# A change to a kernel

A Trainium2 kernel in raw Bass. Each change is traced through the code before it is run; then its result is given, and at the end why.

## The inputs

From the reference program:

~~~python
kernel_name = 'mk_decoder_postln_d1_seqx_r8_0b9aef'
~~~

The reference program's inputs, by name, type and shape:

~~~text
x: float32 [16, 256, 128]
ctx_1024: float32 [16, 1601, 128]
L0_attn_Wr: float32 [128, 128]
L0_attn_Wk: float32 [128, 128]
L0_attn_Wv: float32 [128, 128]
L0_attn_Wo: float32 [128, 128]
L0_attn_decay: float32 [128]
L0_attn_ln_w: float32 [128]
L0_xattn_Wq: float32 [128, 1024]
L0_xattn_bq: float32 [1024]
L0_xattn_Wk: float32 [128, 1024]
L0_xattn_bk: float32 [1024]
L0_xattn_Wv: float32 [128, 1024]
L0_xattn_bv: float32 [1024]
L0_xattn_Wo: float32 [1024, 128]
L0_xattn_bo: float32 [128]
L0_ffn_Wr: float32 [128, 8]
L0_ffn_W1: float32 [8, 128, 512]
L0_ffn_W2: float32 [8, 512, 128]
~~~

## The kernel

This version passes the check below. Parts that the changes do not touch are left out, as marked.

~~~python
from contextlib import ExitStack
import concourse.bass as bass
from concourse import mybir
P = 128
F32 = mybir.dt.float32
F32R = mybir.dt.float32r
I32 = mybir.dt.int32
ALU = mybir.AluOpType
ACT = mybir.ActivationFunctionType
AX = mybir.AxisListType
HELD = 1
HELD_EXP = 4
class Chain:
    def __init__(self, eng, sem):
        self.eng, self.sem, self.base, self.steps = eng, sem, 0, 0
    def __call__(self, instruction):
        instruction.then_inc(self.sem, 1)
        self.steps += 1
        self.eng.wait_ge(self.sem, self.base + self.steps)
    def enter(self, turn, per_turn):
        self.start = self.base + self.steps
        self.base, self.steps, self.per_turn = self.start + turn * per_turn, 0, per_turn
    def leave(self, turns):
        assert self.steps == self.per_turn, (self.steps, self.per_turn)
        self.base, self.steps = self.start + turns * self.per_turn, 0
def decoder_layer(nc, x, ctx, Wr, Wk, Wv, Wo, decay, ln_w, xWq, xbq, xWk, xbk, xWv, xbv, xWo, xbo,
                  fWr, fW1, fW2, out):
    B, T, D = x.shape
    KEYS = ctx.shape[1]
    AD = xWq.shape[1]
    DH = 64
    H = AD // DH
    NJ = H // 2
    QT = T // P
    KT = -(-KEYS // P)
    KREM = KEYS - (KT - 1) * P
    NT = B * QT
    E = fWr.shape[1]
    F = fW1.shape[2]
    FC = F // P
    CAP = max(-(-B * T // E), 1)
    ST = CAP // P
    SLOTS = E * CAP
    AB = B // 2
    ATILES = 2 * QT
    AN = 2 * T
    SCALE = DH ** -0.5
    NG = NT // 4
    assert D == P and QT == 2 and H == 16 and CAP % P == 0 and B % 2 == 0 and ATILES == 4
    CH = (KEYS - 1) // 4
    assert 4 * CH + 1 == KEYS and CH % 2 == 0
    KEY0 = [0, CH, 2 * CH, 3 * CH]
    WID = [CH, CH, CH + 2, CH + 2]
    KPAD = KEYS + 1
    PART = [0, CH, 2 * CH, 3 * CH + 1, KEYS]
    xe_dram = nc.dram_tensor("slots_in", [SLOTS, D], F32, kind="Internal").ap()
    ye_dram = nc.dram_tensor("slots_out", [SLOTS + 1, D], F32, kind="Internal").ap()
    with ExitStack() as stack:
        def sb(name, shape, dt=F32):
            return stack.enter_context(nc.sbuf_tensor(name, shape, dt))
        def sem(name):
            return stack.enter_context(nc.semaphore(name))
        ps = stack.enter_context(nc.psum_tensor("ps", [P, 8, 512], F32))
# ... lines 64 to 100 left out
        x1T_all = sb("x1T_all", [P, B * T])
        r_all = sb("r_all", [P, B * NJ + 1, 2 * QT])
        prob_T = sb("prob_T", [P, 2, KT, T])
        region = prob_T[:, :, :, :].rearrange("p h k t -> p (h k t)")
        xT, th, ksb, y, ysq, t2 = (region[:, n * AN:(n + 1) * AN] for n in range(6))
        t1 = region[:, NT * P:NT * P + AN] if NT * P > 6 * AN else region[:, 6 * AN:7 * AN]
# ... lines 107 to 118 left out
        pad = sb("pad", [P, 4])
        ctx_raw = sb("ctx_raw", [P, KT, P])
        ctx_f = sb("ctx_f", [P, KEYS])
        ctx_hi = sb("ctx_hi", [P, KPAD], F32R)
# ... lines 123 to 128 left out
        q_lo = sb("q_lo", [P, 2, T], F32R)
        r_cur = sb("r_cur", [P, 1, 2 * QT])
        prob = sb("prob", [P, 2, KT * P])
        v_pair = sb("v_pair", [P, KT, P])
        mx = sb("mx", [P, 2, 4])
        nmx = sb("nmx", [P, 2])
# ... lines 135 to 137 left out
        rden = sb("rden", [P, 4])
        rspread = sb("rspread", [P, QT, P])
        rdT = sb("rdT", [P, QT, P])
        x2_rows = sb("x2_rows", [P, QT, P])
        heads_T = sb("heads_T", [P, NJ, T])
        logit = sb("logit", [P, NT, E])
# ... lines 144 to 226 left out
        rden_ok = sem("rden_ok")
        pv_ok = sem("pv_ok")
        rdT_ok = sem("rdT_ok")
        norm_ok = sem("norm_ok")
        y_ps = sem("y_ps")
        y_read = sem("y_read")
# ... lines 233 to 260 left out
        RING = (4, 5, 7)
        NRB = len(RING)
        K_CHUNKS = [list(range(4 * c, min(4 * c + 4, KT))) for c in range(-(-KT // 4))]
        NC = len(K_CHUNKS)
        assert NC == 4
        CHUNKS = ([("v", 0, c) for c in range(NC)] + [("t", 0, c) for c in range(NC - 1)] + [("q", 0, 0)] +
                  [("t", 0, NC - 1)] + [("t", u, c) for u in (1, 2, 3) for c in range(NC)])
        NRING = len(CHUNKS)
        assert NRING % NRB == 0
        AT = {key: i for i, key in enumerate(CHUNKS)}
        BY_ACT = {("v", 0): 1, ("t", 0): 1, ("t", 1): 2, ("t", 2): 2, ("t", 3): 2}
        OWNER = ["query" if kind == "q" else "act" if c < BY_ACT[kind, u] else "dve" for kind, u, c in CHUNKS]
        RING_ACT = OWNER.count("act")
        RING_DVE = OWNER.count("dve")
        RING_FULL = RING_ACT + RING_DVE
        def filled(i):
            return i + 1 - OWNER[:i + 1].count("query")
        QBANK = RING[AT[("q", 0, 0)] % NRB]
        def emptied(i):
            return OWNER[:i + 1].count("act"), OWNER[:i + 1].count("dve")
        C_IN = ctx.rearrange("b k d -> (b k) d")
        block = stack.enter_context(nc.Block())
        @block.sync
        def _(sp):
            for held in (f_out, g_out,):
                sp.sem_inc(held, HELD)
            def load(dst, src, loaded=weights_in):
                sp.dma_start(dst, src).then_inc(loaded, 16)
# ... lines 289 to 306 left out
            def load_tokens(i, dst, loaded):
                sp.dma_start(dst[:, :, :], x[bass.ds(i * 2, 2)].rearrange(
                    "b (t p) d -> p (b t) d", p=P)).then_inc(loaded, 16)
# ... lines 310 to 317 left out
            def load_context(b):
                sp.dma_start(ctx_raw[:, 0:KT - 1, :], C_IN[bass.ds(b * KEYS, (KT - 1) * P)].rearrange(
                    "(t p) d -> p t d", p=P)).then_inc(ctx_in, 16)
                sp.dma_start(ctx_raw[0:KREM, KT - 1, :],
                             C_IN[bass.ds(b * KEYS + (KT - 1) * P, KREM)]).then_inc(ctx_in, 16)
            load_context(0)
            with sp.Fori(1, B) as b:
                sp.wait_ge(ctx_tr, b * NC + HELD)
                load_context(b)
            sp.wait_ge(ctx_tr, B * NC + HELD)
            load_context(0)
            def load_weights(i, s):
                sp.dma_start(w1_sb[:, s, :], fW1[bass.ds(i * 2 + s, 1)].rearrange(
                    "o d f -> (o d) f")).then_inc(f_in[s], 16)
                sp.dma_start(w2_sb[:, s, :, :], fW2[bass.ds(i * 2 + s, 1)].rearrange(
                    "o (c p) d -> p (o c) d", p=P)).then_inc(f_in[s], 16)
            def load_slots(i, s):
                sp.dma_start(xe[:, s, :, :], xe_dram[bass.ds(i * (2 * CAP) + s * CAP, CAP)].rearrange(
                    "(t p) d -> p t d", p=P)).then_inc(f_in[s], 16)
            def store_outputs(i, s):
                sp.wait_ge(f_y_sb, i * 2 + s + 1 + HELD)
                sp.dma_start(ye_dram[bass.ds(i * (2 * CAP) + s * CAP, CAP)].rearrange(
                    "(t p) d -> p t d", p=P), ye[:, s, :, :]).then_inc(f_out, 16)
# ... lines 341 to 360 left out
        def _(pool):
# ... lines 362 to 375 left out
            nc.gpsimd.memset(wk_T[:, :, :, :], 0.0).then_inc(zero_parts, 1)
            own(nc.gpsimd.memset(v_pair[:, KT - 1, :], 0.0))
            own(nc.gpsimd.memset(prob[:, 0, :], 0.0))
            nc.gpsimd.memset(prob[:, 1, :], 0.0).then_inc(masks_ready, 1)
            pool.wait_ge(masks_ready, 4)
            def power(dst, src, ready, count, done):
                pool.wait_ge(ready, count)
                nc.gpsimd.tensor_tensor(dst, src, minus_half[:, 0:src.shape[-1]], ALU.pow).then_inc(done, 1)
# ... lines 384 to 388 left out
            def stage_tokens(b):
                pool.wait_ge(q_ps, b * NJ + HELD)
                nc.gpsimd.tensor_copy(x1T_cur[:, :], x1T_all[:, bass.ds(b * T, T)]).then_inc(x1T_staged, 1)
            def stage_pair(pair, j):
                pool.wait_ge(consts_ready, 1)
                pool.wait_ge(q_ps, pair + HELD)
                pool.wait_ge(q_f_ok, pair + HELD)
                nc.gpsimd.tensor_copy(m_cur[:, :, :], m_tab[:, bass.ds(j * 2, 2), :]).then_inc(m_staged, 1)
                nc.gpsimd.tensor_copy(qb_cur[:, :], qb_tab[:, bass.ds(j * 2, 2)]).then_inc(m_staged, 1)
            def finish_norm(b, n_batches):
                power(rstd[:, 0:QT], ve[:, 0:QT], b_var, n_batches, b_pow)
                pool.wait_ge(consts_ready, 1)
                pool.wait_ge(b_pow, n_batches)
                for qt in range(QT):
                    last = nc.gpsimd.tensor_scalar(x2_rows[:, qt, :], hrow[:, qt, :], mv[:, qt, 0:1],
                                                   rstd[:, qt:qt + 1], ALU.subtract, ALU.mult)
                last.then_inc(x2_rows_ok, 1)
                pool.wait_ge(x2_rows_ok, n_batches)
                nc.gpsimd.tensor_copy(x_all[:, bass.ds(b * QT, QT), :], x2_rows[:, :, :]).then_inc(x2_ok, 1)
            pool.wait_ge(a_x1T_kept, AB + HELD)
            stage_tokens(0)
# ... lines 410 to 437 left out
        def _(act):
            for held in (q_f_ok, a_x1T_kept, ring_act, f_relu,):
                act.sem_inc(held, HELD)
            act.sem_inc(exp_ok, HELD_EXP)
            copy = nc.scalar.copy
            act.wait_ge(tern_in, 16 * 6)
            nc.scalar.activation(dec[:, 0:1], decay_c[:, :], ACT.Exp, scale=-1.0).then_inc(decay_exp, 1)
            act.wait_ge(setup_tr, 1)
            copy(wq_T[:, :, :], ps[:, 1:3, :].rearrange("p a (b n) -> p (a b) n", n=P)).then_inc(setup_ev_act, 1)
            act.wait_ge(setup_tr, 3)
            copy(w_T[:, 0:3, :], ps[:, 0, 0:3 * P].rearrange("p (m n) -> p m n", m=3)).then_inc(setup_ev_act, 1)
            act.wait_ge(setup_mm, 1)
            nc.scalar.mul(m_tab[:, :, :], ps[:, 0:4, :].rearrange("p a (b n) -> p (a b) n", n=P), SCALE)\
                .then_inc(tables_act, 1)
            def tokens(i):
                act.wait_ge(a_xT_ps, i + 1 + HELD)
                copy(xT[:, :], ps[:, 0, :]).then_inc(a_xT, 1)
            def keys(i):
                act.wait_ge(a_rkv, i * 3 + 2)
                copy(ksb[:, :], ps[:, 2, :]).then_inc(a_gate, 1)
            def gate(i):
                act.wait_ge(a_rkv, i * 3 + 1)
                nc.scalar.activation(th[:, :], ps[:, 1, :], ACT.Tanh, scale=0.5).then_inc(a_gate, 1)
            def squares(i):
                act.wait_ge(a_y, i + 1)
                act.wait_ge(a_o, i * 2 + HELD)
                nc.scalar.activation(ysq[:, :], y[:, :], ACT.Square).then_inc(a_ysq, 1)
            def keep_x1T(i):
                act.wait_ge(a_x1T_ps, i + 1 + HELD)
                copy(x1Ts[:, :], ps[:, 6, :]).then_inc(a_x1T, 1)
                copy(x1T_all[:, bass.ds(i * AN, AN)], ps[:, 6, :]).then_inc(a_x1T_kept, 1)
            def step(i, first):
                tokens(i)
                act.wait_ge(a_kv, i)
                keys(i)
                squares(i - 1)
                gate(i)
                if not first:
                    keep_x1T(i - 2)
# ... lines 477 to 484 left out
            keep_x1T(AB - 1)
            def query_out(n_pairs):
                act.wait_ge(q_ps, n_pairs + HELD)
                nc.scalar.activation(q_f[:, 0, :], ps[:, QBANK, 0:T], ACT.Identity, bias=qb_cur[:, 0:1])
                nc.scalar.activation(q_f[:, 1, :], ps[:, QBANK, T:2 * T], ACT.Identity, bias=qb_cur[:, 1:2])\
                    .then_inc(q_f_ok, 1)
            def query_high(n_pairs):
                act.wait_ge(q_f_ok, n_pairs + HELD)
                copy(q_hi[:, :, :], q_f[:, :, :]).then_inc(q_hi_ok, 1)
            act.wait_ge(m_staged, 2)
            query_out(1)
            query_high(1)
            def context_high(n_batches):
                for c, tiles in enumerate(K_CHUNKS):
                    n = sum(P if k < KT - 1 else KREM for k in tiles)
                    k0 = tiles[0] * P
                    act.wait_ge(ctx_tr, n_batches * NC + c + 1 + HELD)
                    copy(ctx_hi[:, k0:k0 + n], ps[:, RING[c % NRB], 0:n]).then_inc(ctx_hi_ok, 1)
                    copy(ctx_f[:, k0:k0 + n], ps[:, RING[c % NRB], 0:n]).then_inc(ctx_f_ok, 1)
            context_high(0)
            with act.Fori(0, B) as b:
                with act.Fori(0, NJ) as j:
                    pair = b * NJ + j
                    def ring(key):
                        i = AT[key]
                        if OWNER[i] != "act":
                            return
                        kind, u, c = key
                        act.wait_ge(ring_full, pair * RING_FULL + filled(i))
                        src = ps[:, RING[i % NRB], :].rearrange("p (k n) -> p k n", n=P)
                        tiles = K_CHUNKS[c]
                        if kind == "v":
                            copy(v_pair[:, tiles[0]:tiles[-1] + 1, :], src[:, 0:len(tiles), :])\
                                .then_inc(ring_act, 1)
                        else:
                            copy(prob_T[:, u % 2, tiles[0]:tiles[-1] + 1, u // 2 * P:u // 2 * P + P],
                                 src[:, 0:len(tiles), :]).then_inc(ring_act, 1)
                    def exps(u):
                        act.wait_ge(row_max, pair * 4 + u + 1)
                        bias = nbias[:, u % 2:u % 2 + 1]
                        for c in range(4):
                            nc.scalar.activation(prob[:, u % 2, PART[c]:PART[c + 1]],
                                                 ps[:, c, PART[c] - KEY0[c]:PART[c + 1] - KEY0[c]], ACT.Exp,
                                                 bias=bias, accum_out=esum[:, u, c:c + 1]).then_inc(exp_ok, 1)
                    def spread(qt):
                        act.wait_ge(pv_ok, pair * 2 + qt + 1)
                        copy(rdT[:, qt, :], ps[:, 6, 2 * qt * P + P:2 * qt * P + 2 * P]).then_inc(rdT_ok, 1)
                    ring(("v", 0, 0))
                    exps(0)
                    for c in range(NC):
                        ring(("t", 0, c))
                    exps(1)
                    act.wait_ge(q_lo_ok, pair + 1 + HELD)
                    act.wait_ge(m_staged, pair * 2 + 4)
                    query_out(pair + 2)
                    for c in range(NC):
                        ring(("t", 1, c))
                    exps(2)
                    for c in range(NC):
                        ring(("t", 2, c))
                    exps(3)
                    spread(0)
                    for c in range(NC):
                        ring(("t", 3, c))
                    act.wait_ge(scores, pair * 16 + 16)
                    query_high(pair + 2)
                    spread(1)
                context_high(b + 1)
            with act.Fori(0, NG // 2) as i:
                for s in range(2):
                    act.wait_ge(c_tr, i * 2 + s + 1 + HELD)
                    copy(x2T[s], ps[:, s, :]).then_inc(c_xT, 1)
            act.wait_ge(c_lm, 1)
            nc.scalar.activation(ex[:, :, :], lm[:, :, :], ACT.Exp).then_inc(c_exp, 1)
            with act.Fori(0, E // 2) as i:
                for s in range(2):
                    act.wait_ge(f_tr, i * 2 + s + 1)
                    copy(xeT[:, s, :], ps[:, 0 + s, 0:CAP]).then_inc(f_xT, 1)
                    for f in range(FC):
                        act.wait_ge(f_h, i * (2 * FC) + s * FC + f + 1)
                        nc.scalar.activation(hT[:, s, f, :], ps[:, 2 + f, 0:CAP], ACT.Relu).then_inc(f_relu, 1)
        @block.vector
        def _(dve):
            for held in (a_h, q_lo_ok, ring_dve, norm_ok, y_read, c_logit_kept, f_y_sb, a_r,):
                dve.sem_inc(held, HELD)
            own = Chain(dve, dve_own)
            v = nc.vector
            dve.wait_ge(tern_in, 16 * 6)
            own(v.tensor_reduce(w_sum[:, :], w_rows[:, :, :], AX.X, ALU.add, apply_absolute_value=True))
            own(v.tensor_scalar(w_scale[:, :], w_sum[:, :], 1.0 / D, 1e-5, ALU.mult, ALU.max))
            own(v.tensor_scalar(w_half[:, :], w_scale[:, :], 0.5, None, ALU.mult))
            own(v.tensor_scalar(w_nhalf[:, :], w_scale[:, :], -0.5, None, ALU.mult))
            for m in range(4):
                own(v.tensor_scalar(w_tmp[:, m, :], w_rows[:, m, :], w_half[:, m:m + 1], None, ALU.is_gt))
                own(v.scalar_tensor_tensor(w_tern[:, m, :], w_rows[:, m, :], w_nhalf[:, m:m + 1],
                                           w_tmp[:, m, :], ALU.is_lt, ALU.subtract))
                own(v.scalar_tensor_tensor(w_tmp[:, m, :], w_tern[:, m, :], w_scale[:, m:m + 1],
                                           w_rows[:, m, :], ALU.mult, ALU.add))
                v.tensor_tensor(w_tern[:, m, :], w_rows[:, m, :], w_tmp[:, m, :], ALU.subtract)\
                    .then_inc(tern_ready, 1)
            dve.wait_ge(zero_parts, 1)
            dve.wait_ge(setup_tr, 2)
            v.tensor_copy(wk_T[0:64, 0, :, :], ps[0:64, 3:5, :].rearrange("p a (b n) -> p (a b) n", n=P))\
                .then_inc(setup_ev_dve, 1)
            v.tensor_copy(wk_T[64:P, 1, :, :], ps[64:P, 3:5, :].rearrange("p a (b n) -> p (a b) n", n=P))\
                .then_inc(setup_ev_dve, 1)
            dve.wait_ge(setup_tr, 3)
            dve.wait_ge(setup_ev_act, 2)
            v.tensor_scalar(w_T[:, 3, :], ps[:, 0, 3 * P:4 * P], lnw_c[:, :], None, ALU.mult)\
                .then_inc(setup_ev_dve, 1)
            own(v.memset(bk_m[:, :, :], 0.0))
# ... lines 596 to 620 left out
            def carry_wait(n=0):
                v.memset(pad[:, n:n + 1], 0.0)
            def moments(tiles):
                for t in range(tiles):
                    last = v.bn_stats(stats[:, t, :], hrow[:, t, :])
                own(last)
                carry_wait()
                for t in range(tiles):
                    last = v.bn_aggr(mv[:, t, :], stats[:, t, :])
                own(last)
            flat = lambda a: a[:, :, :].rearrange("p b t -> p (b t)")
            def key_value(i):
                dve.wait_ge(a_gate, i * 2 + 1)
                dve.wait_ge(a_rkv, i * 3 + 3)
                v.tensor_tensor(t1[:, :], ksb[:, :], ps[:, 3, :], ALU.mult).then_inc(a_kv, 1)
                dve.wait_ge(a_kv, i + 1)
                v.tensor_tensor(t2[:, :], t1[:, :], flat(inv_scale), ALU.mult).then_inc(a_kv2, 1)
            def state(i):
                dve.wait_ge(a_kv2, i + 1)
                own(v.tensor_tensor_scan(t1[:, :], flat(carry), t2[:, :], 0.0, ALU.mult, ALU.add))
                v.tensor_tensor(t2[:, :], t1[:, :], flat(half_scale), ALU.mult).then_inc(a_state, 1)
            def gated(i):
                dve.wait_ge(a_gate, i * 2 + 2)
                dve.wait_ge(a_state, i + 1)
                v.scalar_tensor_tensor(y[:, :], th[:, :], 1.0, t2[:, :], ALU.add, ALU.mult).then_inc(a_y, 1)
            def mean_square(i):
                dve.wait_ge(a_o, i * 2 + 2 + HELD)
                v.tensor_scalar(ms[:, :], ps[:, 5, 0:4], 1.0 / D, 1e-6, ALU.mult, ALU.add).then_inc(a_var, 1)
            def residual(i):
                dve.wait_ge(a_xres, i * 16 + 16)
                dve.wait_ge(a_pow, i * 2 + 1)
                for t in range(4):
                    last = v.scalar_tensor_tensor(hrow[:, t, :], ps[:, 4, t * P:t * P + P], rms[:, t:t + 1],
                                                  xres[:, t, :], ALU.mult, ALU.add)
                last.then_inc(a_h, 1)
                dve.wait_ge(a_h, i + 1 + HELD)
                moments(4)
                v.tensor_scalar(ve[:, :], mv[:, :, 1], 1e-5, None, ALU.add).then_inc(a_var, 1)
            def normed(i):
                dve.wait_ge(a_pow, i * 2 + 2)
                dve.wait_ge(a_x1_kept, i + HELD)
                dve.wait_ge(a_x1T_ps, i + HELD)
                for t in range(4):
                    last = v.tensor_scalar(x1s[:, t, :], hrow[:, t, :], mv[:, t, 0:1], rstd[:, t:t + 1],
                                           ALU.subtract, ALU.mult)
                last.then_inc(a_x1, 1)
            def row_parts(i):
                dve.wait_ge(a_r_ps, i + 1)
                for bb in range(2):
                    for qt in range(QT):
                        t = bb * QT + qt
                        last = v.tensor_tensor(r_all[:, bass.ds(i * 2 * NJ + bb * NJ, NJ), 2 * qt:2 * qt + 2],
                                               ps[:, 7, t * H:t * H + H].rearrange("p (j h) -> p j h", h=2),
                                               kb_const[:, :].rearrange("p (j h) -> p j h", h=2), ALU.add)
                last.then_inc(a_r, 1)
# ... lines 676 to 678 left out
            def step(i, first):
                key_value(i)
                mean_square(i - 1)
                state(i)
                residual(i - 1)
                gated(i)
                if not first:
                    row_parts(i - 2)
                normed(i - 1)
# ... lines 688 to 698 left out
            def query_low(n_pairs):
                dve.wait_ge(q_hi_ok, n_pairs)
                v.tensor_tensor(q_lo[:, :, :], q_f[:, :, :], q_hi[:, :, :].bitcast(F32), ALU.subtract)\
                    .then_inc(q_lo_ok, 1)
            query_low(1)
            PAIR_STEPS = 1 + 4 * 2 + 2 * 2
            def context_low(n_batches):
                for c, tiles in enumerate(K_CHUNKS):
                    n = sum(P if k < KT - 1 else KREM for k in tiles)
                    k0 = tiles[0] * P
                    dve.wait_ge(ctx_f_ok, n_batches * NC + c + 1)
                    v.tensor_tensor(ctx_lo[:, k0:k0 + n], ctx_f[:, k0:k0 + n],
                                    ctx_hi[:, k0:k0 + n].bitcast(F32), ALU.subtract).then_inc(ctx_lo_ok, 1)
            def stage_r(pair):
                own(v.tensor_copy(r_cur[:, :, :], r_all[:, bass.ds(pair, 1), :]))
            context_low(0)
            own(v.memset(r_all[:, B * NJ:B * NJ + 1, :], 0.0))
            own(v.tensor_copy(r_cur[:, :, :], r_all[:, 0:1, :]))
            with dve.Fori(0, B) as b:
                start = own.base + own.steps
                EPI = 1 + 2
                with dve.Fori(0, NJ) as j:
                    pair = b * NJ + j
                    own.base, own.steps = start + b * (NJ * PAIR_STEPS + EPI) + j * PAIR_STEPS, 0
                    def ring(key):
                        i = AT[key]
                        if OWNER[i] != "dve":
                            return
                        kind, u, c = key
                        dve.wait_ge(ring_full, pair * RING_FULL + filled(i))
                        src = ps[:, RING[i % NRB], :].rearrange("p (k n) -> p k n", n=P)
                        tiles = K_CHUNKS[c]
                        if kind == "v":
                            rows = KREM if tiles[-1] == KT - 1 else P
                            v.tensor_copy(v_pair[0:rows, tiles[0]:tiles[-1] + 1, :],
                                          src[0:rows, 0:len(tiles), :]).then_inc(ring_dve, 1)
                        else:
                            v.tensor_copy(prob_T[:, u % 2, tiles[0]:tiles[-1] + 1, u // 2 * P:u // 2 * P + P],
                                          src[:, 0:len(tiles), :]).then_inc(ring_dve, 1)
                    def maxima(u):
                        s = u % 2
                        for c in range(4):
                            dve.wait_ge(scores, pair * 16 + 4 * u + c + 1)
                            last = v.tensor_reduce(mx[:, s, c:c + 1], ps[:, c, 0:WID[c]], AX.X, ALU.max)
                        own(last)
                        own(v.tensor_reduce(nmx[:, s:s + 1], mx[:, s, :], AX.X, ALU.max, negate=True))
                        r = r_cur[:, 0, u:u + 1]
                        v.scalar_tensor_tensor(nbias[:, s:s + 1], nmx[:, s:s + 1], r, r, ALU.subtract,
                                               ALU.add).then_inc(row_max, 1)
                    def row_sums(qt):
                        dve.wait_ge(exp_ok, pair * 16 + 8 * qt + 8 + HELD_EXP)
                        own(v.tensor_reduce(den[:, 2 * qt:2 * qt + 2], esum[:, 2 * qt:2 * qt + 2, :], AX.X, ALU.add))
                        own(v.reciprocal(rden[:, 2 * qt:2 * qt + 2], den[:, 2 * qt:2 * qt + 2]))
                        v.tensor_copy(rspread[:, qt, :].rearrange("p (h d) -> p h d", h=2),
                                      rden[:, 2 * qt:2 * qt + 2, None].broadcast_to([P, 2, DH])).then_inc(rden_ok, 1)
                    def normalise(qt):
                        dve.wait_ge(rdT_ok, pair * 2 + qt + 1)
                        v.tensor_tensor(heads_T[:, bass.ds(j, 1), qt * P:qt * P + P],
                                        ps[:, 6, 2 * qt * P:2 * qt * P + P].rearrange("p (a n) -> p a n", a=1),
                                        rdT[:, qt:qt + 1, :], ALU.mult).then_inc(norm_ok, 1)
                    maxima(0)
                    for c in range(NC):
                        ring(("v", 0, c))
                    maxima(1)
                    for c in range(NC):
                        ring(("t", 0, c))
                    maxima(2)
                    for c in range(NC):
                        ring(("t", 1, c))
                    row_sums(0)
                    maxima(3)
                    for c in range(NC):
                        ring(("t", 2, c))
                    row_sums(1)
                    normalise(0)
                    for c in range(NC):
                        ring(("t", 3, c))
                    query_low(pair + 2)
                    dve.wait_ge(row_max, pair * 4 + 4)
                    stage_r(pair + 1)
                    normalise(1)
                assert own.steps == PAIR_STEPS, own.steps
                own.base, own.steps = start + b * (NJ * PAIR_STEPS + EPI) + NJ * PAIR_STEPS, 0
                context_low(b + 1)
                dve.wait_ge(a_x1_kept, AB + HELD)
                dve.wait_ge(x2_ok, b + HELD)
                own(v.tensor_tensor(hrow[:, 0:QT, :], x_all[:, bass.ds(b * QT, QT), :],
                                    bo_all[:, None, :].broadcast_to([P, QT, P]), ALU.add))
                dve.wait_ge(y_ps, b + 1)
                v.tensor_tensor(hrow[:, 0:QT, :], ps[:, 6, 0:QT * P].rearrange("p (t n) -> p t n", n=P),
                                hrow[:, 0:QT, :], ALU.add)\
                    .then_inc(y_read, 1)
                dve.wait_ge(y_read, b + 1 + HELD)
                moments(QT)
                v.tensor_scalar(ve[:, 0:QT], mv[:, 0:QT, 1], 1e-5, None, ALU.add).then_inc(b_var, 1)
                assert own.steps == EPI, own.steps
            own.base, own.steps = start + B * (NJ * PAIR_STEPS + EPI), 0
            dve.wait_ge(x2_ok, B + HELD)
            with dve.Fori(0, NG // 2) as i:
                dve.wait_ge(c_tr, i * 2 + HELD)
                carry_wait()
                for s in range(2):
                    v.tensor_copy(x2s[s], x_all[:, bass.ds(i * 8 + 4 * s, 4), :]).then_inc(c_staged, 1)
                for s in range(2):
                    dve.wait_ge(c_logit, i * 2 + s + 1)
                    carry_wait(1 + s)
                    v.tensor_copy(logit[:, bass.ds(i * 8 + 4 * s, 4), :],
                                  ps[:, 2 + s, 0:4 * E].rearrange("p (t e) -> p t e", e=E)).then_inc(c_logit_kept, 1)
            dve.wait_ge(c_logit_kept, NG + HELD)
            over = lambda a: a[:, :, None].broadcast_to([P, NT, E])
            own(v.tensor_reduce(tmax[:, :], logit[:, :, :], AX.X, ALU.max))
            v.tensor_tensor(lm[:, :, :], logit[:, :, :], over(tmax), ALU.subtract).then_inc(c_lm, 1)
            dve.wait_ge(c_lm, 1)
            own(v.tensor_scalar(rk[:, :, :], lm[:, :, :], 0.0, None, ALU.is_ge))
            own(v.scalar_tensor_tensor(one_hot[:, :, :].rearrange("p t e -> p (t e)"),
                                       rk[:, :, :].rearrange("p t e -> p (t e)"), -float(E),
                                       iota8[:, :, :].rearrange("p t e -> p (t e)"), ALU.mult, ALU.add))
            own(v.tensor_reduce(vmin[:, :], one_hot[:, :, :], AX.X, ALU.min))
            v.tensor_tensor(rk[:, :, :], one_hot[:, :, :], over(vmin), ALU.is_equal).then_inc(c_hot, 1)
            dve.wait_ge(c_exp, 1)
            own(v.tensor_reduce(tden[:, :], ex[:, :, :], AX.X, ALU.add))
            own(v.reciprocal(ptok[:, :], tden[:, :]))
            own(v.memset(cmask[:, :, :], 1.0))
            own(v.memset(cmask[:, :, 0:1], 0.0))
            dve.wait_ge(c_rank_ps, 2)
# ... lines 824 to 867 left out
        def _(pe):
            for held in (ctx_tr, q_ps, c_tr, a_x1T_ps, a_xT_ps, a_o, f_y,):
                pe.sem_inc(held, HELD)
            mm = nc.tensor.matmul
            tr = nc.tensor.transpose
            pe.wait_ge(masks_ready, 6)
# ... lines 874 to 886 left out
            for h in range(H):
                last = mm(ps[:, h // 4, h % 4 * P:h % 4 * P + P], wq_T[:, h // 2, :], wk_T[:, h % 2, h // 2, :],
                          start=True, stop=True)
            last.then_inc(setup_mm, 1)
            pe.wait_ge(weights_in, 16 * 7)
            pe.wait_ge(setup_ev_dve, 4)
            for h in range(H):
                mm(ps[:, 5, h:h + 1], wk_T[:, h % 2, h // 2, :], bq_c[:, h // 2:h // 2 + 1], start=True, stop=True)
            for j in range(NJ):
                mm(ps[:, 5, H + 2 * j:H + 2 * j + 2], wq_T[:, j, :], bk_m[:, j, :], start=True, stop=True)
            for j in range(NJ):
                mm(ps[:, 5, 2 * H + 2 * j:2 * H + 2 * j + 2], bq_c[:, j:j + 1].broadcast_to([P, P]), bk_m[:, j, :],
                   start=True, stop=True)
            for j in range(NJ):
                last = mm(ps[:, 6, 0:P], bv_c[:, j:j + 1].broadcast_to([P, P]), wo_rows[:, j, :],
                          start=(j == 0), stop=(j == NJ - 1))
            last.then_inc(setup_mm, 1)
            pe.wait_ge(tables_act, 1)
            pe.wait_ge(tables_dve, 4)
            def token_transposes(i):
                pe.wait_ge(a_x, i * 16 + 16)
                for t in range(4):
                    last = tr(ps[:, 0, t * P:t * P + P], xs[:, t, :], ident[:, :])
                last.then_inc(a_xT_ps, 1)
            def rkv(i):
                pe.wait_ge(a_xT, i + 1)
                for m in range(3):
                    mm(ps[:, 1 + m, :], w_T[:, m, :], xT[:, :], start=True, stop=True).then_inc(a_rkv, 1)
            def out_product(i):
                pe.wait_ge(a_y, i + 1)
                for t in range(4):
                    last = mm(ps[:, 4, t * P:t * P + P], y[:, t * P:t * P + P], w_T[:, 3, :], start=True, stop=True)
                last.then_inc(a_o, 1)
                pe.wait_ge(a_ysq, i + 1)
                for t in range(4):
                    last = mm(ps[:, 5, t:t + 1], ysq[:, t * P:t * P + P], ones[:, 0:1], start=True, stop=True)
                last.then_inc(a_o, 1)
            def x1_products(i):
                pe.wait_ge(a_x1, i + 1)
                pe.wait_ge(a_x1T_kept, i + HELD)
                for t in range(4):
                    last = tr(ps[:, 6, t * P:t * P + P], x1s[:, t, :], ident[:, :])
                last.then_inc(a_x1T_ps, 1)
                pe.wait_ge(a_x1T, i + 1)
                pe.wait_ge(a_r, i + HELD)
                for t in range(4):
                    last = mm(ps[:, 7, t * H:t * H + H], x1Ts[:, t * P:t * P + P], kb_tab[:, :], start=True, stop=True)
                last.then_inc(a_r_ps, 1)
            def step(i, first):
                token_transposes(i)
                pe.wait_ge(a_gate, i * 2)
                pe.wait_ge(a_kv, i)
                rkv(i)
                out_product(i - 1)
                if not first:
                    x1_products(i - 2)
            token_transposes(0)
            rkv(0)
            step(1, True)
            with pe.Fori(2, AB) as i:
                step(i, False)
            out_product(AB - 1)
            x1_products(AB - 2)
            x1_products(AB - 1)
            pe.wait_ge(a_r, AB + HELD)
            pe.wait_ge(a_x1T_kept, AB + HELD)
            def queries():
                for h in range(2):
                    last = mm(ps[:, QBANK, h * T:h * T + T], m_cur[:, h, :], x1T_cur[:, :], start=True, stop=True)
                last.then_inc(q_ps, 1)
            pe.wait_ge(x1T_staged, 1)
            pe.wait_ge(m_staged, 2)
            queries()
            def context(n_batches, chunks):
                for c in chunks:
                    if c == 0:
                        pe.wait_ge(ctx_in, n_batches * 32 + 32)
                    if c >= NRB:
                        pe.wait_ge(ctx_f_ok, n_batches * NC + c - NRB + 1)
                    for n, k in enumerate(K_CHUNKS[c]):
                        rows = P if k < KT - 1 else KREM
                        last = tr(ps[:, RING[c % NRB], n * P:n * P + rows], ctx_raw[0:rows, k, :],
                                  ident[0:rows, 0:rows])
                    last.then_inc(ctx_tr, 1)
            pe.wait_ge(q_f_ok, 1 + HELD)
            context(0, range(NC))
            EARLY = 1
            with pe.Fori(0, B) as b:
                with pe.Fori(0, NJ) as j:
                    pair = b * NJ + j
                    def unit_scores(u):
                        h, q0 = u % 2, u // 2 * P
                        for c in range(4):
                            pe.wait_ge(exp_ok, pair * 16 + 4 * (u - 1) + c + 1 + HELD_EXP)
                            o = ps[:, c, 0:WID[c]]
                            k0, k1 = KEY0[c], KEY0[c] + WID[c]
                            mm(o, q_hi[:, h, q0:q0 + P], ctx_hi[:, k0:k1], start=True, stop=False)
                            mm(o, q_hi[:, h, q0:q0 + P], ctx_lo[:, k0:k1], start=False, stop=False)
                            mm(o, q_lo[:, h, q0:q0 + P], ctx_hi[:, k0:k1], start=False, stop=True)\
                                .then_inc(scores, 1)
                    def ring(key):
                        i = AT[key]
                        kind, u, c = key
                        if i >= NRB:
                            na, nd = emptied(i - NRB)
                            if OWNER[i - NRB] == "act":
                                pe.wait_ge(ring_act, pair * RING_ACT + na + HELD)
                            elif OWNER[i - NRB] == "dve":
                                pe.wait_ge(ring_dve, pair * RING_DVE + nd + HELD)
                            else:
                                pe.wait_ge(q_f_ok, pair + 2 + HELD)
                        if kind == "q":
                            pe.wait_ge(m_staged, pair * 2 + 4)
                            queries()
                            return
                        bank = RING[i % NRB]
                        for n, k in enumerate(K_CHUNKS[c]):
                            if kind == "v":
                                rows = P if k < KT - 1 else KREM
                                last = mm(ps[0:rows, bank, n * P:n * P + P], ctx_f[:, k * P:k * P + rows],
                                          wv_rows[:, bass.ds(j * P, P)], start=True, stop=True)
                            else:
                                last = tr(ps[:, bank, n * P:n * P + P], prob[:, u % 2, k * P:k * P + P], ident[:, :])
                        last.then_inc(ring_full, 1)
                    def transposed(u):
                        for c in range(NC):
                            parts = next(n for n in range(1, 5) if PART[n] >= min(KEYS, (K_CHUNKS[c][-1] + 1) * P))
                            pe.wait_ge(exp_ok, pair * 16 + 4 * u + parts + HELD_EXP)
                            if (u, c) == (0, NC - 1):
                                ring(("q", 0, 0))
                            ring(("t", u, c))
                    def values(qt, chunks, last_filled):
                        col = 2 * qt * P
                        for c in chunks:
                            i = AT["t", 2 * qt + 1, c]
                            if i > last_filled - NRB:
                                na, nd = emptied(i)
                                if OWNER[i] == "act":
                                    pe.wait_ge(ring_act, pair * RING_ACT + na + HELD)
                                else:
                                    pe.wait_ge(ring_dve, pair * RING_DVE + nd + HELD)
                            for k, h in ((k, h) for k in K_CHUNKS[c] for h in range(2)):
                                mm(ps[h * DH:h * DH + DH, 6, col:col + P], v_pair[:, k, h * DH:h * DH + DH],
                                   prob_T[:, h, k, qt * P:qt * P + P], start=(k == 0), stop=(k == KT - 1))
                        if c == NC - 1:
                            pe.wait_ge(rden_ok, pair * 2 + qt + 1)
                            tr(ps[:, 6, col + P:col + 2 * P], rspread[:, qt, :], ident[:, :]).then_inc(pv_ok, 1)
                    pe.wait_ge(ctx_f_ok, b * NC + NC)
                    pe.wait_ge(ctx_lo_ok, b * NC + NC)
                    pe.wait_ge(q_lo_ok, pair + 1 + HELD)
                    unit_scores(0)
                    for c in range(NC):
                        ring(("v", 0, c))
                    unit_scores(1)
                    transposed(0)
                    pe.wait_ge(norm_ok, pair * 2 + HELD)
                    pe.wait_ge(y_read, b + HELD)
                    unit_scores(2)
                    transposed(1)
                    values(0, range(0, EARLY), AT["t", 1, NC - 1])
                    unit_scores(3)
                    transposed(2)
                    values(0, range(EARLY, NC), AT["t", 2, NC - 1])
                    transposed(3)
                    pe.wait_ge(norm_ok, pair * 2 + 1 + HELD)
                    values(1, range(NC), AT["t", 3, NC - 1])
                context(b + 1, range(NC - 1))
                pe.wait_ge(norm_ok, b * (2 * NJ) + 2 * NJ + HELD)
                for qt in range(QT):
                    for jj in range(NJ):
                        last = mm(ps[:, 6, qt * P:qt * P + P], heads_T[:, jj, qt * P:qt * P + P],
                                  wo_rows[:, jj, :], start=(jj == 0), stop=(jj == NJ - 1))
                    if qt == 0:
                        context(b + 1, [NC - 1])
                last.then_inc(y_ps, 1)
            pe.wait_ge(y_read, B + HELD)
            pe.wait_ge(q_lo_ok, B * NJ + 1 + HELD)
            with pe.Fori(0, NG // 2) as i:
                for s in range(2):
                    pe.wait_ge(c_staged, i * 2 + s + 1)
                    for t in range(4):
                        last = tr(ps[:, s, t * P:t * P + P], x2s[s][:, t, :], ident[:, :])
                    last.then_inc(c_tr, 1)
                for s in range(2):
                    pe.wait_ge(c_xT, i * 2 + s + 1)
                    pe.wait_ge(c_logit_kept, i * 2 + HELD)
                    for t in range(4):
                        last = mm(ps[:, 2 + s, t * E:t * E + E], x2T[s][:, t * P:t * P + P], fwr_sb[:, :],
                                  start=True, stop=True)
                    last.then_inc(c_logit, 1)
            pe.wait_ge(c_hot, 1)
            hot = rk[:, :, :].rearrange("p t e -> p (t e)")
            mm(ps[:, 0, 0:NT * E], tri[:, :], hot, start=True, stop=True).then_inc(c_rank_ps, 1)
            mm(ps[:, 1, 0:NT * E], ones[:, :], hot, start=True, stop=True).then_inc(c_rank_ps, 1)
            pe.wait_ge(c_dest, 1)
            with pe.Fori(0, E // 2) as i:
                for s in range(2):
                    pe.wait_ge(f_in[s], i * 48 + 48)
                    for t in range(ST):
                        last = tr(ps[:, s, t * P:t * P + P], xe[:, s, t, :], ident[:, :])
                    last.then_inc(f_tr, 1)
                    pe.wait_ge(f_xT, i * 2 + s + 1)
                    pe.wait_ge(f_relu, i * (2 * FC) + s * FC + HELD)
                    for f in range(FC):
                        mm(ps[:, 2 + f, 0:CAP], w1_sb[:, s, f * P:f * P + P], xeT[:, s, :], start=True, stop=True)\
                            .then_inc(f_h, 1)
                    pe.wait_ge(f_relu, i * (2 * FC) + s * FC + FC + HELD)
                    pe.wait_ge(f_y_sb, i * 2 + HELD)
                    for t in range(ST):
                        for f in range(FC):
                            last = mm(ps[:, 6 + s, t * P:t * P + P], hT[:, s, f, t * P:t * P + P],
                                      w2_sb[:, s, f, :], start=(f == 0), stop=(f == FC - 1))
                    last.then_inc(f_y, 1)
_INS = ['x', 'ctx_1024', 'L0_attn_Wr', 'L0_attn_Wk', 'L0_attn_Wv', 'L0_attn_Wo', 'L0_attn_decay', 'L0_attn_ln_w',
        'L0_xattn_Wq', 'L0_xattn_bq', 'L0_xattn_Wk', 'L0_xattn_bk', 'L0_xattn_Wv', 'L0_xattn_bv', 'L0_xattn_Wo',
        'L0_xattn_bo', 'L0_ffn_Wr', 'L0_ffn_W1', 'L0_ffn_W2']
def kernel(**inputs):
# ... lines 1104 to 1109 left out
    for name in _INS:
        a = _np.ascontiguousarray(inputs[name])
        arrays[f"in_{name}_dram"] = a
        args.append(nc.dram_tensor(f"in_{name}_dram", a.shape, _mybir.dt.from_np(a.dtype), kind="ExternalInput").ap())
    shape = inputs["x"].shape
    args.append(nc.dram_tensor("out_0_dram", shape, _mybir.dt.float32, kind="ExternalOutput").ap())
# ... lines 1116 to 1119 left out
~~~

## The check

Each version is built for the chip and then run in the instruction-level simulator with its race detector on. The run must end, and the outputs must be finite and agree with the reference within bounds. A version can fail by a data race, a semaphore race, a deadlock, NaN or inf, wrong values, a read of memory that it has not written, or a refusal by the build. The simulator fills memory that was never written with NaN and refuses most reads of bytes that still belong to an earlier tile. The race detector takes semaphore waits and drains, with what follows from them, as order. Queue order serves between TensorE's matmuls and transposes, except in the row-tile case below; on another engine it does not order a compute instruction's write after an earlier compute instruction's read, whatever the distance. It also counts as data races, when nothing orders them, two engines on one PSUM bank and 32-partition quadrant, reads included; two matmuls from different row tiles of one tiling mode into one bank and quadrant; and two Pool instructions in which different Q7 cores both read or both write the same 16 partitions, the cores being counted from each operand's start partition. A wait on an engine's compute instruction covers its earlier compute instructions. Most reads of SBUF or PSUM bytes last written under another tensor's name are refused, padding included.

## Change 1, to the kernel above

~~~diff
--- before.py
+++ after.py
@@ -526,9 +526,10 @@
                             nc.scalar.activation(prob[:, u % 2, PART[c]:PART[c + 1]],
                                                  ps[:, c, PART[c] - KEY0[c]:PART[c + 1] - KEY0[c]], ACT.Exp,
                                                  bias=bias, accum_out=esum[:, u, c:c + 1]).then_inc(exp_ok, 1)
-                    def spread(qt):
-                        act.wait_ge(pv_ok, pair * 2 + qt + 1)
-                        copy(rdT[:, qt, :], ps[:, 6, 2 * qt * P + P:2 * qt * P + 2 * P]).then_inc(rdT_ok, 1)
+                    def spread():
+                        act.wait_ge(pv_ok, pair * 2 + 2)
+                        copy(rdT[:, :, :], ps[:, 6, :].rearrange("p (q n) -> p q n", n=2 * P)[:, :, P:2 * P])\
+                            .then_inc(rdT_ok, 1)
                     ring(("v", 0, 0))
                     exps(0)
                     for c in range(NC):
@@ -543,12 +544,11 @@
                     for c in range(NC):
                         ring(("t", 2, c))
                     exps(3)
-                    spread(0)
                     for c in range(NC):
                         ring(("t", 3, c))
                     act.wait_ge(scores, pair * 16 + 16)
                     query_high(pair + 2)
-                    spread(1)
+                    spread()
                 context_high(b + 1)
             with act.Fori(0, NG // 2) as i:
                 for s in range(2):
@@ -752,7 +752,7 @@
                         v.tensor_copy(rspread[:, qt, :].rearrange("p (h d) -> p h d", h=2),
                                       rden[:, 2 * qt:2 * qt + 2, None].broadcast_to([P, 2, DH])).then_inc(rden_ok, 1)
                     def normalise(qt):
-                        dve.wait_ge(rdT_ok, pair * 2 + qt + 1)
+                        dve.wait_ge(rdT_ok, pair + 1)
                         v.tensor_tensor(heads_T[:, bass.ds(j, 1), qt * P:qt * P + P],
                                         ps[:, 6, 2 * qt * P:2 * qt * P + P].rearrange("p (a n) -> p a n", a=1),
                                         rdT[:, qt:qt + 1, :], ALU.mult).then_inc(norm_ok, 1)
@@ -770,12 +770,12 @@
                     for c in range(NC):
                         ring(("t", 2, c))
                     row_sums(1)
-                    normalise(0)
                     for c in range(NC):
                         ring(("t", 3, c))
                     query_low(pair + 2)
                     dve.wait_ge(row_max, pair * 4 + 4)
                     stage_r(pair + 1)
+                    normalise(0)
                     normalise(1)
                 assert own.steps == PAIR_STEPS, own.steps
                 own.base, own.steps = start + b * (NJ * PAIR_STEPS + EPI) + NJ * PAIR_STEPS, 0
@@ -970,7 +970,6 @@
                     last.then_inc(ctx_tr, 1)
             pe.wait_ge(q_f_ok, 1 + HELD)
             context(0, range(NC))
-            EARLY = 1
             with pe.Fori(0, B) as b:
                 with pe.Fori(0, NJ) as j:
                     pair = b * NJ + j
@@ -1015,21 +1014,25 @@
                             if (u, c) == (0, NC - 1):
                                 ring(("q", 0, 0))
                             ring(("t", u, c))
-                    def values(qt, chunks, last_filled):
-                        col = 2 * qt * P
+                    def values(chunks):
+                        both = ps[:, 6, :].rearrange("p (q n) -> p q n", n=2 * P)
                         for c in chunks:
-                            i = AT["t", 2 * qt + 1, c]
-                            if i > last_filled - NRB:
+                            for u in (2, 3):
+                                i = AT["t", u, c]
                                 na, nd = emptied(i)
+                                if u == 2 and OWNER[i] == OWNER[AT["t", 3, c]]:
+                                    continue
                                 if OWNER[i] == "act":
                                     pe.wait_ge(ring_act, pair * RING_ACT + na + HELD)
                                 else:
                                     pe.wait_ge(ring_dve, pair * RING_DVE + nd + HELD)
                             for k, h in ((k, h) for k in K_CHUNKS[c] for h in range(2)):
-                                mm(ps[h * DH:h * DH + DH, 6, col:col + P], v_pair[:, k, h * DH:h * DH + DH],
-                                   prob_T[:, h, k, qt * P:qt * P + P], start=(k == 0), stop=(k == KT - 1))
-                        if c == NC - 1:
+                                mm(both[h * DH:h * DH + DH, :, 0:P], v_pair[:, k, h * DH:h * DH + DH],
+                                   prob_T[:, h, k, :].rearrange("p (q n) -> p q n", n=P),
+                                   start=(k == 0), stop=(k == KT - 1))
+                        for qt in range(QT):
                             pe.wait_ge(rden_ok, pair * 2 + qt + 1)
+                            col = 2 * qt * P
                             tr(ps[:, 6, col + P:col + 2 * P], rspread[:, qt, :], ident[:, :]).then_inc(pv_ok, 1)
                     pe.wait_ge(ctx_f_ok, b * NC + NC)
                     pe.wait_ge(ctx_lo_ok, b * NC + NC)
@@ -1039,17 +1042,14 @@
                         ring(("v", 0, c))
                     unit_scores(1)
                     transposed(0)
+                    unit_scores(2)
+                    transposed(1)
+                    unit_scores(3)
+                    transposed(2)
+                    transposed(3)
                     pe.wait_ge(norm_ok, pair * 2 + HELD)
                     pe.wait_ge(y_read, b + HELD)
-                    unit_scores(2)
-                    transposed(1)
-                    values(0, range(0, EARLY), AT["t", 1, NC - 1])
-                    unit_scores(3)
-                    transposed(2)
-                    values(0, range(EARLY, NC), AT["t", 2, NC - 1])
-                    transposed(3)
-                    pe.wait_ge(norm_ok, pair * 2 + 1 + HELD)
-                    values(1, range(NC), AT["t", 3, NC - 1])
+                    values(range(NC))
                 context(b + 1, range(NC - 1))
                 pe.wait_ge(norm_ok, b * (2 * NJ) + 2 * NJ + HELD)
                 for qt in range(QT):
~~~

### Trace

1. Hunks in diff order.
 - ACT `spread`: one call, wait `pv_ok >= pair*2+2`, one copy of two 128-column blocks of bank 6 into `rdT`, one `rdT_ok` increment per pair instead of two.
 - ACT loop: `spread(0)` after `exps(3)` removed; `spread()` last.
 - DVE `normalise`: waits `rdT_ok >= pair+1`.
 - DVE loop: `normalise(0)` moved behind `stage_r`.
 - PE: `EARLY` removed.
 - PE `values`: one group per head over both query tiles, output `both[h*64.., :, 0:P]` in bank 6, new ring waits, both `rspread` transposes at the end.
 - PE loop: `norm_ok`/`y_read` waits moved to before `values`; the second `norm_ok` wait removed.

2. Legality of the new operands. `both` is bank 6 seen as [P,2,256]; the output slice is [64,2,128], columns 0-127 and 256-383, 256 fp32 inside one 2 KiB bank. The moving operand `prob_T[:, h, k, :]` is T=256 elements as [P,2,128]; the stationary is `v_pair` [P,64]. Counts agree, and the partition dimension remains dim 0. The ACT source is columns 128-255 and 384-511 as [P,2,128], matching `rdT` [P,2,128]. These are ordinary fp32 patterns.

3. Does interleaving h=0 and h=1 break accumulation? `start=(k == 0)` occurs once per h. The Trainium skill's PSUM page says the first matmul clears the bits for the whole bank, but only in the quadrants it writes. h=0 writes partitions 0-63 (quadrants 0,1), h=1 writes 64-127 (quadrants 2,3). Neither clears the other. One start now covers both column blocks, so a second start for the second query tile is not needed. The `rspread` transposes follow all matmuls of both groups, so whatever flags they carry cannot disturb a later addition. Row tiles: K is 128 partitions for every matmul, so there are no different row tiles. Sums are right.

4. Are all `prob_T` chunks written before `values` reads them? Owners: act has t0 chunk 0; t1, t2, t3 chunks 0-1; v chunk 0. Thus `RING_ACT` = 8; dve has the other 12. In `values`, t2 and t3 have equal owners for every c, so u=2 always hits `continue` and u=3 waits. c=0: `ring_act >= pair*8+7+HELD`; c=1: 8; c=2: `ring_dve >= pair*12+11+HELD`; c=3: 12. Each count covers earlier evictions of the same engine. The odd one is t0 chunk 1, written by DVE, while c=1 waits only on ACT. Was it waited elsewhere? `ring(key)` waits for `emptied(i - NRB)` at each fill, so before the final fill (i=20) every slot up to 17 has been waited on by PE. t0 chunk 1 is i=5, and all v chunks are i=0..3. Only i=18,19,20 (t3 chunks 1,2,3) remain, and `values` waits for those. No stale chunk remains.

5. Next pair's ring writes. v chunks 0-2 fill without a wait (`i >= NRB` false). They reuse banks last filled by t3 chunks 1,2,3, all waited in `values` at c=1,2,3. The same holds for `context(b+1, ...)`. Evictions into `prob_T` or `v_pair` for the next pair wait on `ring_full` from PE instructions issued after `values`, and a wait on an engine's compute instruction covers its earlier compute instructions.

6. Bank 6 order. Writers: PE `values`, two transposes, `wo_rows` products. Readers: ACT `spread`, DVE `normalise`, DVE y addition. Pair 0: `norm_ok >= 1` is met by HELD; PE computes; `pv_ok` becomes 1, 2; ACT waits 2, so no PE work on bank 6 remains; `rdT_ok`=1; DVE waits 1, so ACT's read has ended before DVE's begins; `norm_ok` becomes 2, 3. Pair 1: PE waits `1*2+1`=3, both normalises of pair 0. Middle pair p: `pv_ok` 2p+2, `rdT_ok` p+1, `norm_ok` wait 2p+1. Last pair of batch b: products wait `norm_ok >= 16b+16+1`, all sixteen multiples. Batch b+1 waits `y_read >= b+1+HELD`, still ahead of the first bank 6 write. No two engines meet there.

7. Single buffers whose old guards moved.
 - `rspread`: the next pair's `row_sums` writes it; DVE first passed `rdT_ok`, hence `pv_ok` for both transposes.
 - `rden`: its reader, the `rspread` copy, increments `rden_ok`; PE, ACT and `rdT_ok` bring that back to DVE before the next reciprocal. This orders a DVE write after its earlier read.
 - `rdT`: ACT's next write needs `pv_ok` of the next pair, which follows PE's `norm_ok` wait for both multiplies.
 - `heads_T`: batch b+1 writes come after `pv_ok` from PE instructions that follow batch b's products.
 - `prob`: `exps(2)` needs `row_max` from scores of unit 2, which PE issues after `transposed(0)`; `exps(3)` likewise after `transposed(1)`. Unchanged.
 - `r_cur`: `stage_r` still follows the `row_max` wait, and `normalise` does not touch it.
 - `q_lo`: `query_low` waits `q_hi_ok`, which follows all 16 scores. Unchanged.

8. Can the later `normalise(0)` deadlock? DVE runs t2 evictions, `row_sums(1)`, t3 evictions, `query_low`, `stage_r`, then waits for `spread()`. ACT runs `exps(3)`, t3 evictions, `query_high`, then waits `pv_ok`. PE needs the t3 evictions, `rden_ok` 2p+1 and 2p+2, and the previous pair's `norm_ok`; each precedes the waits of DVE and ACT. `query_low` needs `query_high`, which needs only the sixteen scores. `row_sums(1)` needs `exps(3)`, which needs `row_max` from `maxima(3)`, before it on DVE. PE reaches `unit_scores(3)` after `transposed(1)`, whose slots are emptied by evictions ahead of `exps(2)` and `maxima(3)`. No cycle.

9. Counting. `normalise` is outside `own`, so the steps stay 1+8+4=13 and `assert own.steps == PAIR_STEPS` holds. `norm_ok` still gets two increments per pair, `pv_ok` two, `rdT_ok` one, each from one engine. Lines left out include Pool's loop and parts of `kernel`; no printed line uses `rdT_ok` elsewhere.

10. Every place closes. The riskiest new access is the merged `prob_T` read, above all t0 chunk 1 written by DVE; `pe.wait_ge(ring_dve, pair * RING_DVE + nd + HELD)` in `ring` closes it through slot reuse. The forecast is that the version passes.

Verdict before the run: it passes the check (chance of passing: 90 in 100).

### Result

The version passed the check. It also gave the right result on a Trainium2 chip.

## Why change 1 passed

A near version failed with a data race:

~~~text
PsumBankConflict: PSUM bank conflict (core 0): Activation READ(ps) and the earlier PE WRITE(ps) both use PSUM bank 6, partitions 0-31, and nothing orders them: the earlier instruction is PE instruction #418 and engine Activation is only synchronized with PE instructions through #417.
Prior Instruction I-2423 :  PE Matmult wait:S[rden_ok]>=R[PE_tmp_2420] out=[dt.float32@ps_set+3456:[[4096, 128], [1, 128]]] in=[dt.float32@ident_set:[[128, 128], [1, 128]], dt.float32@rspread_set+128:[[256, 128], [1, 128]]] start_tensor_calc=True stop_tensor_calc=True is_transpose=True tile_size=(128, 128) tile_position=(0, 0)  update:S[pv_ok]++1
[cut]
~~~

From that version to this one:

~~~diff
--- before.py
+++ after.py
@@ -527,7 +527,8 @@
                                                  ps[:, c, PART[c] - KEY0[c]:PART[c + 1] - KEY0[c]], ACT.Exp,
                                                  bias=bias, accum_out=esum[:, u, c:c + 1]).then_inc(exp_ok, 1)
-                    def spread(qt):
-                        act.wait_ge(pv_ok, pair * 2 + qt + 1)
-                        copy(rdT[:, qt, :], ps[:, 6, 2 * qt * P + P:2 * qt * P + 2 * P]).then_inc(rdT_ok, 1)
+                    def spread():
+                        act.wait_ge(pv_ok, pair * 2 + 2)
+                        copy(rdT[:, :, :], ps[:, 6, :].rearrange("p (q n) -> p q n", n=2 * P)[:, :, P:2 * P])\
+                            .then_inc(rdT_ok, 1)
                     ring(("v", 0, 0))
                     exps(0)
@@ -548,6 +549,5 @@
                     act.wait_ge(scores, pair * 16 + 16)
                     query_high(pair + 2)
-                    spread(0)
-                    spread(1)
+                    spread()
                 context_high(b + 1)
             with act.Fori(0, NG // 2) as i:
@@ -753,5 +753,5 @@
                                       rden[:, 2 * qt:2 * qt + 2, None].broadcast_to([P, 2, DH])).then_inc(rden_ok, 1)
                     def normalise(qt):
-                        dve.wait_ge(rdT_ok, pair * 2 + qt + 1)
+                        dve.wait_ge(rdT_ok, pair + 1)
                         v.tensor_tensor(heads_T[:, bass.ds(j, 1), qt * P:qt * P + P],
                                         ps[:, 6, 2 * qt * P:2 * qt * P + P].rearrange("p (a n) -> p a n", a=1),
~~~

The riskiest place is bank 6. `values` issues two `rspread` transposes back to back, into columns 128-255 and 384-511, and each increments `pv_ok`. ACT reads both column blocks from that bank.

`act.wait_ge(pv_ok, pair * 2 + 2)` keeps it right. Each pair adds two, so the value requires both transposes, and a wait covers earlier PE instructions, hence the value matmuls too.

The near version called `spread(0)` with `pair * 2 + qt + 1`, which the first transpose alone satisfies. Its message names the prior write `ps_set+3456` = 6*512 + 384, reading `rspread_set+128`: the second transpose. ACT was synchronized only through #417, and the write was #418. The reader is likely `spread(0)`, since `spread(1)` waits for the second increment. Different columns do not help: the check's rule and the Trainium skill's PSUM page both judge by bank and 32-partition quadrant.

The other end is held too: `dve.wait_ge(rdT_ok, pair + 1)` follows the single ACT copy, so the DVE multiplies begin after ACT has left the bank. In the near version `normalise(0)` waited only for the first of two `rdT_ok` increments, so DVE could likely read beside `spread(1)`; that pair was not run to a message. The next pair's PE writes wait for `norm_ok >= pair*2 + HELD`.

The trace in hindsight. The forecast was right. Step 6 decided it: `pv_ok` reaches 2 before ACT reads, so both transposes are done. The near version's message bears on exactly that, though step 10 ranked the merged `prob_T` read as riskiest instead.

Step 8 is false in "which needs only the sixteen scores": `query_high` also waits `q_f_ok >= n_pairs + HELD`, and stands behind the t3 evictions in ACT's code. `query_out(pair + 2)` earlier on ACT supplies it, so no cycle arises.

The recounts hold: 8 ACT and 12 DVE evictions, t0 chunk 1 at index 5, 13 own steps. The pass settles the merged two-block output and deadlock doubts; the chip gave the right result as well. Step 9 notes left-out lines without resting on them.

To carry over. When transposes into one PSUM bank are moved back to back, check that the other engine's first read waits for the last of them, not just the one whose columns it reads, and that the next reader engine waits for that read to end.
